# A change to a kernel

A Trainium2 kernel in raw Bass. Each change is traced through the code before it is run; then its result is given, and at the end why.

## The inputs

From the reference program:

~~~python
kernel_name = 'mk_decoder_preln_d1_seqx_r4_7cb0f6'
~~~

The reference program's inputs, by name, type and shape:

~~~text
x: float32 [2, 1024, 256]
ctx_768: float32 [2, 77, 192]
L0_attn_Wq: float32 [256, 256]
L0_attn_bq: float32 [256]
L0_attn_Wk: float32 [256, 256]
L0_attn_bk: float32 [256]
L0_attn_Wv: float32 [256, 256]
L0_attn_bv: float32 [256]
L0_attn_Wo: float32 [256, 256]
L0_attn_bo: float32 [256]
L0_attn_Wrf: float32 [1, 16, 16, 64]
L0_xattn_Wq: float32 [256, 256]
L0_xattn_bq: float32 [256]
L0_xattn_Wk: float32 [192, 256]
L0_xattn_bk: float32 [256]
L0_xattn_Wv: float32 [192, 256]
L0_xattn_bv: float32 [256]
L0_xattn_Wo: float32 [256, 256]
L0_xattn_bo: float32 [256]
L0_ffn_w_q: float32 [256, 512]
L0_ffn_w_k: float32 [256, 512]
L0_ffn_w_gate: float32 [256, 64]
L0_ffn_value_experts: float32 [8, 8, 256, 64]
L0_ffn_output_experts: float32 [8, 8, 64, 256]
~~~

## The kernel

This version passes the check below. Parts that the changes do not touch are left out, as marked.

~~~python
import concourse.bass as bass
from concourse import mybir
from contextlib import ExitStack
def decoder_layer(nc: bass.Bass, d, out: bass.AP):
    fp32 = mybir.dt.float32
    fp32r = mybir.dt.float32r
    bf16 = mybir.dt.bfloat16
    u32 = mybir.dt.uint32
    ALU = mybir.AluOpType
    ACT = mybir.ActivationFunctionType
    AX = mybir.AxisListType
    ACROSS_MAX = bass.bass_isa.ReduceOp.max
    P = 128
    B, S, D = d["x"].shape
    TT = S // P
    CH = 512
    NC = S // CH
    TC = CH // P
    DA = D // P
    HALF = P // 2
    H1, HD1, NF = 16, 16, 64
    V1W = HD1 + 1
    PAIRS1 = H1 // 2
    WIN = 3 * 2 * V1W
    FIRST_SUMS = H1 // 2 + 2
    EPS_LN = 1e-5
    H2, HD2 = 8, 32
    DCP, SKV = d["ctxT"].shape[0], d["ctxT"].shape[2] // B
# ... lines 29 to 39 left out
    HK = H3 * HD3
    G = H3 * E3
    BLOCKS = [(c, j) for c in range(NC) for j in range(TC * (c + 1))]
    NB = len(BLOCKS)
    NEP = E3 * PAIRS3
    RING = 4
    LAG = 2
    SLOTS = 2
    MASKS = 4
    SUMMED = [(0, 0), (0, 1), (0, 2), (1, 0), (1, 1), (0, 3), (1, 2), (1, 3)]
    SUMMED += [(e, p) for e in range(2, E3) for p in range(PAIRS3)]
    LAST_OF = {e: max(n for n, (x, _) in enumerate(SUMMED) if x == e) for e in range(E3)}
    GW = G + H3
    ctx = ExitStack()
    with ctx:
        def sb(name, shape, dt=fp32):
            return ctx.enter_context(nc.sbuf_tensor(name, shape, dt))
        X = sb("X", [P, B, TT, D])
        WkT, WqT, WvT, WoT = (sb(n, [P, DA, D]) for n in ("WkT", "WqT", "WvT", "WoT"))
        W0 = sb("W0", [P, DA, H1 // DA * NF])
        W2q, W2o = sb("W2q", [P, DA, D]), sb("W2o", [P, DA, D])
        Wg = sb("Wg", [P, DA, 96])
# ... lines 62 to 64 left out
        wide_hi, wide_lo = (sb(n, [P, DA, S], fp32r) for n in ("wide_hi", "wide_lo"))
        cols = sb("cols", [P, 8])
        rows = sb("rows", [P, 3, D])
        const = sb("const", [P, 2 * P + 96 + G + E3])
# ... lines 69 to 74 left out
        neg = sb("neg", [P, 2, P], bf16)
        kblk = sb("kblk", [P, B, DA, 4 * SKV])
        vblk = sb("vblk", [P, B, K2C, WIDE2])
        xT = sb("xT", [P, DA, S])
# ... lines 79 to 84 left out
        shift = sb("shift", [P, 4, 1])
        top = sb("top", [P, 2, H1])
        rc = sb("rc", [P, 2, H1])
        N1_at = lambda k: min(max(0, k - 1), PAIRS1 - 3) * 2 * V1W
        REGION = 15968
        region = sb("region", [P, REGION])
        at = [0]
        def view(words):
            v = region[:, at[0]:at[0] + words]
            at[0] += words
            assert at[0] <= REGION, at
            return v
        W2k = view(2 * D)[0:DCP].rearrange("p (i n) -> p i n", i=2)
        W2v = view(2 * D)[0:DCP].rearrange("p (i n) -> p i n", i=2)
        ctxT = view(2 * B * SKV)[0:DCP].rearrange("p (i n) -> p i n", i=2)
        bv2 = view(D)
        neg_f = view(2 * P).rearrange("p (i s) -> p i s", i=2)
        at[0] = (TT - 1) * H1 * NF
        v2 = view(B * H2 * V2W)[0:SKV].rearrange("p (b h w) -> p b h w", b=B, h=H2)
        at[0] = 0
        E1 = view(TT * H1 * NF).rearrange("p (t n) -> p t n", t=TT)
        kqT = view(DA * S).rearrange("p (a s) -> p a s", a=DA)
        phi_all = view(2 * H1 * NF)
        phi = phi_all.rearrange("p (i n) -> p i n", i=2)
        kk = phi_all.rearrange("p (a s) -> p a s", a=DA)
        V1_all = view((TT - 1) * H1 * V1W + (PAIRS1 - 1) * 2 * V1W + WIN)
        V1 = V1_all[:, 0:TT * H1 * V1W].rearrange("p (t h w) -> p t h w", t=TT, h=H1)
        mk_all = view(TT * H1)
        mk = mk_all.rearrange("p (t h) -> p t h", t=TT)
        ak_all = view(TT * H1)
        ak = ak_all.rearrange("p (t h) -> p t h", t=TT)
        ak_top = view(H1)
        k_max = view(H1)
        N1w = view(PAIRS1 * WIN).rearrange("p (k w) -> p k w", k=PAIRS1)
        at[0] = 0
        N1T = view(CH)
        at[0] = 5 * 1024
        cx = view(2 * D).rearrange("p (i n) -> p i n", i=2)
        cxT = view(2 * DA * P).rearrange("p (i a s) -> p i a s", i=2, a=DA)
        phT = view(2 * H1 * NF).rearrange("p (i n) -> p i n", i=2)
        at[0] = 0
        V3 = view(TT * PAIRS3 * 3 * HD3).rearrange("p (t a k) -> p t a k", t=TT, a=PAIRS3)
        V3_heads = V3.rearrange("p t a (i k) -> p t a i k", i=3)[:, :, :, 0:3:2, :]
        V3_ones = V3[:, :, :, HD3:2 * HD3]
        oT = view(PAIRS3 * S).rearrange("p (a s) -> p a s", a=PAIRS3)
        shared = at[0]
        PT = view(RING * CH).rearrange("p (n s) -> p n s", n=RING)
        after = at[0]
        at[0] = shared
        g3, gw, one = (view(TT * G).rearrange("p (t h e) -> p t h e", t=TT, h=H3) for _ in range(3))
        gidx = view(TT * H3).rearrange("p (t h) -> p t h", t=TT)
        at[0] = after
        raw = view(2 * S).rearrange("p (i s) -> p i s", i=2)
        masks = raw.rearrange("p i s -> p (i s)").bitcast(bf16).rearrange("p (n s) -> p n s", n=MASKS)
# ... lines 139 to 149 left out
        hot_rows = nc.dram_tensor("hot_rows", (B, G, S), bf16, kind="Internal").ap()
        gate_rows = nc.dram_tensor("gate_rows", (B, H3, S), fp32, kind="Internal").ap()
        halves_kept = nc.dram_tensor("halves_kept", (2 * E3, 2, P, 4 * D), fp32, kind="Internal").ap()
        ps = ctx.enter_context(nc.psum_tensor("ps", [P, 8, CH], fp32))
        PER = dict(
# ... lines 155 to 170 left out
        sem = {n: ctx.enter_context(nc.semaphore(n)) for n in PER}
        (const_in, cols_in, rows_in, kv_in, side_in, wk_in, shift_made, x_next, front_in, later_in, w3_in, expert_in,
         v2_placed, stored, cleared, blocks_clear, casts, w3_hi, w3_lo, c2k_ps, c2v_ps, c2k_sb, c2v_sb, dve_step) = (
            ctx.enter_context(nc.semaphore(n)) for n in (
                "const_in", "cols_in", "rows_in", "kv_in", "side_in", "wk_in", "shift_made", "x_next", "front_in", "later_in",
                "w3_in", "expert_in", "v2_placed", "stored", "cleared", "blocks_clear", "casts", "w3_hi", "w3_lo",
                "c2k_ps", "c2v_ps", "c2k_sb", "c2v_sb", "dve_step"))
        rows_kept, gates_in = (ctx.enter_context(nc.semaphore(n)) for n in ("rows_kept", "gates_in"))
        x_in = [ctx.enter_context(nc.semaphore(f"x_in{i}")) for i in range(TT // 2)]
        mask_in = [ctx.enter_context(nc.semaphore(f"mask_in{i}")) for i in range(MASKS)]
        piece_kept, piece_in = ([ctx.enter_context(nc.semaphore(f"{n}{i}")) for i in range(SLOTS)]
                                for n in ("piece_kept", "piece_in"))
        block = ctx.enter_context(nc.Block())
        def until(eng, name, b, k):
            if b * PER[name] + k > 0:
                eng.wait_ge(sem[name], b * PER[name] + k)
        SETUP = 7
        LOADS_KV, LOADS_SIDE, LOADS_FRONT, LOADS_LATER = 3, 2, 3, 4
        N1_RUNS = [(0, 1, 0), (1, PAIRS1 - 1, 2 * V1W), (PAIRS1 - 1, PAIRS1, 4 * V1W)]
        PIECES = 2 * E3
        V2_RUNS = [(h, max(h * SKV, c * P), min((h + 1) * SKV, (c + 1) * P), c)
                   for c in range(K2C) for h in range(FIRST2[c], FIRST2[c] + HEADS2[c])]
        SPLIT_AT = (3, 8)
        ROUND_AT = {(5, 4): 0, (5, 6): 1, (5, 8): 2, (5, 10): 3, (6, 6): 4, (7, 6): 5}
        PARTS = [(p, c * CH, (c + 1) * CH) for p in range(PAIRS3) for c in range(NC)]
        PARTS[-1:] = [(PAIRS3 - 1, CH, CH + CH // 2), (PAIRS3 - 1, CH + CH // 2, S)]
        NORMALISED_AFTER = (0, 1, 4)
        STATS_AT = {3 * t + 6: t for t in range(TT)}
        APPLY_AT = {3 * t + 8: t for t in range(TT)}
        TURN_AT = {3 * t + 9: t for t in range(TT)}
        SQUARES_AT = {1: range(0, 2), 2: range(2, 6), 5: range(6, 10), 6: range(10, 14), 7: range(14, 16)}
        QUERIES_AT = {3: (0,), 4: (1,), 7: (2, 3)}
        OFFSET = (0, 10)
        VALUES_AT = OFFSET[1] + TT + 1
        LAST = VALUES_AT + TT
        GATES_AT, GATE_BANK = (VALUES_AT + 2, VALUES_AT + 5), (6, 5)
        SCORES = [(t, c) for t in range(TT) for c in range(t // TC + 1)]
        SCORES_AT = {3: (0, 1, 2), 4: (3, 4), 5: (5, 6), 6: (7, 8), 7: (9, 10), 8: (11,)}
        MAX_ROW_AT = 9
        PROJECT_AT = (3, 5, 7, 10)
        BY_SCALAR = 5
        SUM_BANK = (3, 7)
        MAX_BANKS = 3
        max_bank = lambda h, m: ((4, 5, 7) if h == 0 else (0, 1, 2))[m % MAX_BANKS]
        PROJECT_FIRST, SCORES_FIRST = 4 * TT, 5 * TT + 4
        ENDS = [sum(TC * (k + 1) for k in range(c + 1)) for c in range(NC)]
        def row_bank(b, a, t):
            return 7 if a else 3 if b else 2 + t % 2
        def due(s, lag):
            return [(a, s - OFFSET[a] - lag) for a in range(2) if 0 <= s - OFFSET[a] - lag < TT]
        def piece_used(eng, b, q):
            if q < E3:
                until(eng, "val_ps", b, (q + 1) * TT)
            else:
                until(eng, "mo_used", b, LAST_OF[q - E3] + 1)
        def piece_here(eng, b, q):
            if b == 0 and q < E3:
                until(eng, "piece_lo", 0, q + 1)
            else:
                eng.wait_ge(piece_in[q % SLOTS], 32 * ((b * PIECES + q - E3) // SLOTS + 1))
        @block.sync
        def _(sp):
# ... lines 233 to 238 left out
            for w, n in ((W2k, "W2k"), (W2v, "W2v"), (ctxT, "ctxT")):
                sp.dma_start(w, d[n]).then_inc(kv_in, 16)
            sp.dma_start(WkT[:, :, :], d["WkT"]).then_inc(wk_in, 16)
            sp.dma_start(cols[:, :], d["cols"]).then_inc(cols_in, 16)
            for w, n in ((bv2, "bv2"), (neg_f, "neg_f")):
                sp.dma_start(w, d[n]).then_inc(side_in, 16)
            sp.dma_start(rows[:, :, :], d["rows"]).then_inc(rows_in, 16)
            for w, n in ((W0, "W0"), (WvT, "WvT"), (WqT, "WqT")):
                sp.dma_start(w[:, :, :], d[n]).then_inc(front_in, 16)
            for w, n in ((WoT, "WoT"), (W2q, "W2q"), (W2o, "W2o"), (Wg, "Wg")):
                sp.dma_start(w[:, :, :], d[n]).then_inc(later_in, 16)
# ... lines 250 to 253 left out
            for h, r0, r1, c in V2_RUNS:
                w0 = (h - FIRST2[c]) * V2W
                sp.dma_start(vblk[r0 - c * P:r1 - c * P, :, c, w0:w0 + V2W],
                             v2[r0 - h * SKV:r1 - h * SKV, :, h, :]).then_inc(v2_placed, 16)
            sp.wait_ge(w3_lo, 1)
            sp.dma_start(expert[:, :], d["W3k"]).then_inc(w3_in, 16)
            sp.wait_ge(w3_lo, 2)
            def keep_rows(b):
                until(sp, "gT_a", b, 1)
                sp.dma_start(hot_rows[b], hot_T).then_inc(rows_kept, 16)
                sp.dma_start(gate_rows[b], gate_T).then_inc(rows_kept, 16)
            def fetch_piece(b, q):
                for half, w in enumerate((expert_hi, expert_lo)):
                    sp.dma_start(w[:, q % SLOTS, :].bitcast(fp32), halves_kept[q, half]
                                 ).then_inc(piece_in[q % SLOTS], 16)
            def fetch_mask(b, n):
                e, p = SUMMED[n]
                for i in range(2):
                    row = (2 * p + i) * E3 + e
                    sp.dma_start(masks[i * HALF:(i + 1) * HALF, n % MASKS, :],
                                 hot_rows[b, row:row + 1, :].broadcast_to([HALF, S])
                                 ).then_inc(mask_in[n % MASKS], 16)
# ... lines 276 to 326 left out
            def clear(what, value):
                pool.memset(what, value).then_inc(cleared, 1)
                cleared_so_far[0] += 1
                pool.wait_ge(cleared, cleared_so_far[0])
            clear(minus_half[:, :], -0.5)
            def piece_low(b, q):
                g = b * PIECES + q
                until(pool, "piece_hi", b, q + 1)
                pool.tensor_tensor(expert_lo[:, g % SLOTS, :], expert[:, :],
                                   expert_hi[:, g % SLOTS, :].bitcast(fp32), ALU.subtract
                                   ).then_inc(sem["piece_lo"], 1)
                until(pool, "piece_lo", b, q + 1)
            def queries_low(b, h):
                i, own = h % 2, HALF * (h % 2)
                until(pool, "qq_ready", b, 2 * h + 1)
                if h >= 2:
                    until(pool, "st_ps", b, (h - 1) * NB)
                pool.tensor_tensor(qx[i][own:own + HALF, :], raw[own:own + HALF, 0, :],
                                   qq[i][own:own + HALF, :].bitcast(fp32), ALU.subtract
                                   ).then_inc(sem["qx_ready"], 1)
                until(pool, "qx_ready", b, h + 1)
# ... lines 348 to 362 left out
                def add_bias(b, a, t):
                    until(pool, "xn_ready", b, a * TT + t + 1)
                    if b + a + t == 0:
                        pool.wait_ge(rows_in, 16)
                    pool.tensor_tensor(X[:, b, t, :], X[:, b, t, :], rows[:, 1 + a, :],
                                       ALU.add).then_inc(sem["bias_added"], 1)
                    until(pool, "bias_added", b, a * TT + t + 1)
                def norm_step(b, a, s):
                    if s < TT:
                        rstd_of(b, a, s)
                    if s and a < 2:
                        add_bias(b, a, s - 1)
# ... lines 375 to 432 left out
                def outputs_low(k):
                    p, c0, c1 = PARTS[k]
                    until(pool, "o_round", b, k + 1)
                    pool.tensor_tensor(o_lo(p)[:, c0:c1], oT[:, p, c0:c1], o_lo(p)[:, c0:c1].bitcast(fp32),
                                       ALU.subtract).then_inc(sem["o_lo_ready"], 1)
                    until(pool, "o_lo_ready", b, k + 1)
# ... lines 439 to 455 left out
        def _(act):
            def copy(dst, src, name):
                act.activation(dst, src, ACT.Copy).then_inc(sem[name], 1)
            def norm_apply(b, a, t):
                i, idx = t % 4, a * TT + t
                until(act, "shift_ready", b, idx + 1)
                if idx >= 2:
                    until(act, "xnT_ps", b, idx - 1)
                act.activation(xn[:, t % 2, :], X[:, b, t, :], ACT.Identity, bias=shift[:, i, 0:1],
                               scale=rstd[:, i, 0:1]).then_inc(sem["xn_ready"], 1)
            def norm_evac(b, a, t):
                until(act, "xnT_ps", b, a * TT + t + 1)
                if a == 2:
                    act.activation(wide_hi[:, :, t * P:(t + 1) * P],
                                   ps[:, 7, 0:D].rearrange("p (a s) -> p a s", a=DA), ACT.Copy)
                copy(xT[:, :, t * P:(t + 1) * P],
                     ps[:, row_bank(b, a, t), 0:D].rearrange("p (a s) -> p a s", a=DA), "xT_ready")
            def biased(dst, n, bank, col, ready, name, b):
                c, half = n // 2, n % 2
                until(act, ready, b, n + 1)
                act.activation(dst[:, half, c * CH:(c + 1) * CH], ps[:, bank + n % 2, :], ACT.Identity,
                               bias=cols[:, col + half:col + half + 1]).then_inc(sem[name], 1)
            def piece_high(b, q):
                g = b * PIECES + q
                act.wait_ge(expert_in, 16 * (g + 1))
                if SLOTS <= q < E3 + SLOTS:
                    piece_used(act, b, q - SLOTS)
                if q >= SLOTS:
                    act.wait_ge(piece_kept[q % SLOTS], 32 * (q // SLOTS))
                copy(expert_hi[:, g % SLOTS, :], expert[:, :], "piece_hi")
            for t in range(TT):
                if t < BY_SCALAR:
                    norm_apply(0, 0, t)
                if t:
                    norm_evac(0, 0, t - 1)
            norm_evac(0, 0, TT - 1)
            def cross_blocks(bb):
                for a in range(DA):
                    for h in range(4):
                        r, col = HD2 * h, (a * B + bb) * SKV
                        last = act.activation(kblk[r:r + HD2, bb, a, h * SKV:(h + 1) * SKV],
                                              ps[r:r + HD2, 7, col:col + SKV], ACT.Identity,
                                              bias=cols[r:r + HD2, 6 + a:7 + a])
                last.then_inc(c2k_sb, 1)
            act.wait_ge(cols_in, 16)
            act.wait_ge(blocks_clear, 2)
            act.wait_ge(c2k_ps, DA)
            for b in range(B):
                for n in range(2 * NC):
                    biased(kqT, n, 2, 2, "k_ps", "k_sb", b)
                until(act, "k_sb", b, 2 * NC)
                act.activation(kk, kqT, ACT.Square).then_inc(sem["kk_sb"], 1)
                for t in range(TT):
                    queries = QUERIES_AT.get(t, ())
                    for n in queries[:1]:
                        biased(kqT, n, 7 - n % 2, 0, "q_ps", "q_sb", b)
                    if t == TT - 1:
                        until(act, "ak_ready", b, 1)
                        act.activation(ak_all, ak_all, ACT.Exp).then_inc(sem["w_ready"], 1)
                    until(act, "fk_sub", b, t + 1)
                    act.activation(E1[:, t, :], E1[:, t, :], ACT.Exp).then_inc(sem["e_ready"], 1)
                    for n in queries[1:]:
                        biased(kqT, n, 7 - n % 2, 0, "q_ps", "q_sb", b)
                    if b == 0 and t < B:
                        cross_blocks(t)
                    if b == 0 and t in (0, 4):
                        i = t // 4
                        act.wait_ge(w3_in, 16 * (i + 1))
                        act.activation(W3_hi[:, i].rearrange("p a n -> p (a n)"), expert[:, :], ACT.Copy
                                       ).then_inc(w3_hi, 1)
                def gates(c):
                    until(act, "gate_ps", b, c + 1)
                    act.activation(g3[:, c * TC:(c + 1) * TC].rearrange("p t h e -> p (t h e)"),
                                   ps[:, GATE_BANK[c], 0:TC * G], ACT.Exp, scale=-1.0).then_inc(sem["gate_exp"], 1)
                def features_exp(a, t):
                    wide, scale = (H1 * NF, 1.0) if a == 0 else (K2, SCALE2)
                    until(act, "f_sub", b, a * TT + t + 1)
                    act.activation(phi[:, t % 2, 0:wide], phi[:, t % 2, 0:wide], ACT.Exp,
                                   scale=scale).then_inc(sem["f_exp"], 1)
                for s in range(LAST):
# ... lines 536 to 541 left out
                    for a, t in due(s, 1):
# ... lines 543 to 546 left out
                        if a == 0:
                            copy(phT[:, i, :], ps[:, 0:2, :].rearrange("p a s -> p (a s)"), "fT_sb")
                        else:
                            act.activation(phT[:, i, 0:CH], ps[:, 0, :], ACT.Copy)
                            copy(phT[0:K2L, i, CH:CH + P], ps[0:K2L, 1, 0:P], "fT_sb")
                    for a, t in due(s, 0):
                        if s != 1:
# ... lines 554 to 574 left out
                def qk_evac(p, n):
                    i, c = n // NC, n % NC
                    until(act, "qk_ps", b, p * 2 * NC + n + 1)
                    if p and n == 0:
                        until(act, "kst_ready", b, 4 * p)
                        until(act, "qx_ready", b, 2 * p)
                        until(act, "kx_ready", b, 2 * p)
                        until(act, "qq_ready", b, 4 * p)
                    act.activation(raw[:, i, c * CH:(c + 1) * CH], ps[:, 6, :], ACT.Copy,
                                   scale=(SCALE3, 1.0)[i]).then_inc(sem["qk_sb"], 1)
                def split(h, k):
                    i, own, oth = h % 2, HALF * (h % 2), HALF * (1 - h % 2)
                    if k == 0:
                        until(act, "qk_sb", b, (h // 2 + 1) * 2 * NC)
                        if h >= 2:
                            until(act, "st_ps", b, (h - 1) * NB)
                        copy(qq[i][own:own + HALF, :], raw[own:own + HALF, 0, :], "qq_ready")
                    elif k == 1:
                        copy(qq[i][oth:oth + HALF, :], raw[own:own + HALF, 0, :], "qq_ready")
                    else:
                        copy(kx[i][own:own + HALF, :], raw[own:own + HALF, 1, :], "kx_ready")
                def rounded(k):
                    p, c0, c1 = PARTS[k]
                    until(act, "oT_ready", b, k + 1)
                    copy(o_lo(p)[:, c0:c1], oT[:, p, c0:c1], "o_round")
                def spread_gates(p):
                    act.wait_ge(rows_kept, 32 * (b + 1))
                    until(act, "oT_ready", b, NC * p)
                    for i in range(2):
                        act.dma_start(gb[i * HALF:(i + 1) * HALF, :],
                                      gate_rows[b, 2 * p + i:2 * p + i + 1, :].broadcast_to([HALF, S])
                                      ).then_inc(gates_in, 16)
                def evacuate(h, c):
                    own, oth, cs = HALF * (h % 2), HALF * (1 - h % 2), slice(c * CH, (c + 1) * CH)
                    until(act, "av_used", b, h * NB + ENDS[c])
                    if h % 2 == 0 and h:
                        until(act, "oT_ready", b, (h // 2 - 1) * NC + c + 1)
                    copy(rden[own:own + HALF, cs], ps[oth:oth + HALF, SUM_BANK[c], :], "o_sb")
                    copy(oT[own:own + HALF, h // 2, cs], ps[own:own + HALF, SUM_BANK[c], :], "o_sb")
# ... lines 614 to 653 left out
        def _(dve):
            steps = [0]
            def step(ins):
                steps[0] += 1
                ins.then_inc(dve_step, 1)
                dve.wait_ge(dve_step, steps[0])
            def norm_stats(b, a, t):
                i, idx = t % 4, a * TT + t
                step(dve.bn_stats(st[:, t % 2, :], X[:, b, t, :]))
                if idx >= 4:
                    until(dve, "shift_ready", b, idx - 3)
                dve.bn_aggr(mv[:, i, :], st[:, t % 2, :]).then_inc(sem["var_ready"], 1)
            dve.memset(kblk[:, :, :, :], 0.0).then_inc(blocks_clear, 1)
            dve.memset(vblk[:, :, :, :], 0.0).then_inc(blocks_clear, 1)
            for t in range(TT):
# ... lines 669 to 671 left out
            for t in range(BY_SCALAR, TT):
                until(dve, "shift_ready", 0, t + 1)
                until(dve, "xn_ready", 0, t)
                until(dve, "xnT_ps", 0, t - 1)
                dve.tensor_scalar(xn[:, t % 2, :], X[:, 0, t, :], mv[:, t % 4, 0:1], rstd[:, t % 4, 0:1],
                                  ALU.subtract, ALU.mult).then_inc(sem["xn_ready"], 1)
            dve.wait_ge(const_in, 16)
            dve.wait_ge(side_in, 16 * LOADS_SIDE)
            dve.tensor_copy(ident_b[:, :], ident).then_inc(casts, 1)
            dve.tensor_copy(neg[:, :, :], neg_f).then_inc(casts, 1)
            step(dve.memset(v2[:, :, :, HD2:V2W], 1.0))
            for bb in range(B):
                dve.wait_ge(c2v_ps, bb + 1)
                dve.tensor_tensor(v2[:, bb, :, 0:HD2],
                                  ps[0:SKV, 6, bb * D:(bb + 1) * D].rearrange("p (h k) -> p h k", h=H2),
                                  bv2[0:SKV].rearrange("p (h k) -> p h k", h=H2),
                                  ALU.add).then_inc(c2v_sb, 1)
            for b in range(B):
                dve.memset(V1[:, :, :, HD1:V1W], 1.0).then_inc(sem["v_ones"], 1)
                dve.memset(V1_all[:, TT * H1 * V1W:], 1.0).then_inc(sem["v_ones"], 1)
                def key_weights():
                    until(dve, "kk_ps", b, 1)
                    step(dve.scalar_tensor_tensor(ak_all, ps[:, 6, 0:TT * H1], -0.5, mk_all, ALU.mult, ALU.add))
                    dve.tensor_reduce(ak_top, ak.rearrange("p t h -> p h t"), AX.X, ALU.max
                                      ).then_inc(sem["ak_top_ready"], 1)
                for t in range(TT):
                    f = ps[:, 2 - 2 * (t % 2):4 - 2 * (t % 2), :].rearrange("p g (a h f) -> p a g h f", a=DA, f=NF)
                    m4 = mk[:, t, :].rearrange("p (a g h) -> p a g h", a=DA, g=2)
                    e4 = E1[:, t, :].rearrange("p (a g h f) -> p a g h f", a=DA, g=2, f=NF)
                    until(dve, "fk_ps", b, t + 1)
                    for a in range(DA):
                        dve.tensor_reduce(m4[:, a], f[:, a], AX.X, ALU.max).then_inc(sem["mk_ready"], 1)
# ... lines 704 to 708 left out
                    for a in range(DA):
                        until(dve, "mk_ready", b, t * DA + a + 1)
                        last = dve.tensor_tensor(e4[:, a], f[:, a],
                                                 m4[:, a].unsqueeze(3).broadcast_to([P, 2, H1 // 4, NF]),
                                                 ALU.subtract)
                    last.then_inc(sem["fk_sub"], 1)
                    if t == TT - 1:
                        until(dve, "k_max_ready", b, 1)
                        dve.tensor_tensor(ak, ak, k_max.unsqueeze(1).broadcast_to([P, TT, H1]),
                                          ALU.subtract).then_inc(sem["ak_ready"], 1)
                    until(dve, "v_ps", b, t + 1)
                    dve.tensor_tensor(V1[:, t, :, 0:HD1],
                                      ps[:, 4 + t % 2, 0:D].rearrange("p (h k) -> p h k", h=H1),
                                      rows[:, 0, :].rearrange("p (h k) -> p h k", h=H1),
                                      ALU.add).then_inc(sem["v_sb"], 1)
                def gates(c):
                    ts = slice(c * TC, (c + 1) * TC)
                    g3f = g3[:, ts].rearrange("p t h e -> p (t h e)")
                    g3c, gwc, onec, hotc, gt, gi = (v[:, ts] for v in (g3, gw, one, hot, gtop, gidx))
# ... lines 728 to 746 left out
                def place_sums():
                    until(dve, "nT_ps", b, 1)
                    until(dve, "windows_clear", b, 1)
                    nT = ps[:, 5, :].rearrange("p (k w) -> p k w", w=HALF)
                    for k0, k1, w0 in N1_RUNS:
                        dve.tensor_copy(N1w[0:HALF, k0:k1, w0:w0 + V1W], nT[0:HALF, k0:k1, 0:V1W]
                                        ).then_inc(sem["n_blk"], 1)
                        dve.tensor_copy(N1w[HALF:P, k0:k1, w0 + V1W:w0 + 2 * V1W], nT[HALF:P, k0:k1, V1W:2 * V1W]
                                        ).then_inc(sem["n_blk"], 1)
                for s in range(LAST):
                    if s - 2 in GATES_AT:
                        gates(GATES_AT.index(s - 2))
                    for a, t in due(s, 0):
                        i = t % 2
                        H = (H1, H2)[a]
                        until(dve, "f_ps", b, a * TT + t + 1)
                        F = (NF, SKV)[a]
# ... lines 764 to 784 left out
                    for a, t in due(s, 2):
                        i = t % 2
                        H, HD, W = (H1, HD1, V1W) if a == 0 else (H2, HD2, V2W)
# ... lines 788 to 806 left out
                def split(h):
                    i, own, oth = h % 2, HALF * (h % 2), HALF * (1 - h % 2)
                    until(dve, "qk_sb", b, (h // 2 + 1) * 2 * NC)
                    if h >= 2:
                        until(dve, "st_ps", b, (h - 1) * NB)
                    dve.tensor_copy(kst[i][own:own + HALF, :], raw[own:own + HALF, 1, :]
                                    ).then_inc(sem["kst_ready"], 1)
                    until(dve, "kst_ready", b, 2 * h + 1)
                    dve.tensor_tensor(kst[i][oth:oth + HALF, :], raw[own:own + HALF, 1, :],
                                      kst[i][own:own + HALF, :].bitcast(fp32), ALU.subtract
                                      ).then_inc(sem["kst_ready"], 1)
                def maximum(h, m):
                    i, (t, c) = h % 2, SCORES[m]
                    if h >= 2 and m == 0:
                        until(dve, "mxT_ps", b, h - 1)
                    w, at_mx = min(CH, (t + 1) * P - c * CH), t if t < TC else t + TC * (c + 1)
                    until(dve, "s_ps", b, h * NB + m + 1)
                    dve.tensor_reduce(mx[:, i, at_mx:at_mx + 1], ps[:, max_bank(h, m), 0:w], AX.X, ALU.max
                                      ).then_inc(sem["s_max"], 1)
                    if m == NB - 1:
                        until(dve, "s_max", b, (h + 1) * NB)
                        dve.tensor_reduce(mx[:, i, TC:TT], mx[:, i, TT:2 * TT].rearrange("p (c t) -> p t c", c=NC),
                                          AX.X, ALU.max).then_inc(sem["tile_max"], 1)
                def max_row(h):
                    i, oth = h % 2, HALF * (1 - h % 2)
                    until(dve, "mxT_ps", b, h + 1)
                    if b == 0 and h < 2:
                        dve.wait_ge(cleared, SETUP)
                    dve.scalar_tensor_tensor(qx[i][oth:oth + TT, :].rearrange("p (t s) -> p t s", t=TT),
                                             ps[0:TT, 6, 0:P].unsqueeze(1).broadcast_to([TT, TT, P]), -1.0,
                                             ident[0:TT, 0:TT].unsqueeze(2).broadcast_to([TT, TT, P]),
                                             ALU.mult, ALU.mult).then_inc(sem["m_row"], 1)
                def inverted(k, c0, c1):
                    until(dve, "o_sb", b, 2 * (NC * (2 * PARTS[k][0] + 1) + c0 // CH) + 1)
                    step(dve.reciprocal(rden[:, c0:c1], rden[:, c0:c1]))
                def weighted(k):
                    p, c0, c1 = PARTS[k]
                    cs = slice(c0, c1)
                    if c0 == 0:
                        dve.wait_ge(gates_in, 32 * (b * PAIRS3 + p + 1))
                    step(dve.tensor_tensor(rden[:, cs], rden[:, cs], gb[:, cs], ALU.mult))
                    until(dve, "o_sb", b, 2 * (NC * (2 * p + 1) + c0 // CH + 1))
                    dve.tensor_tensor(oT[:, p, cs], oT[:, p, cs], rden[:, cs], ALU.mult
                                      ).then_inc(sem["oT_ready"], 1)
                def normalise(k):
                    inverted(k, *PARTS[k][1:])
                    weighted(k)
# ... lines 854 to 880 left out
                def masked(n):
                    p, i = SUMMED[n][1], n % 2
                    dve.wait_ge(mask_in[n % MASKS], 32 * ((b * NEP + n) // MASKS + 1))
                    if n < 2:
                        until(dve, "st_ps", b, (H3 - 1 + n) * NB)
                    else:
                        until(dve, "mo_used", b, n - 1)
                    dve.tensor_tensor(kst[i][:, :], oT[:, p, :], masks[:, n % MASKS, :], ALU.mult
                                      ).then_inc(sem["mo_hi_ready"], 1)
                    until(dve, "o_lo_ready", b, min(NC * (p + 1), len(PARTS) - 1) + p // (PAIRS3 - 1))
                    dve.tensor_tensor(qq[i][:, :], o_lo(p).bitcast(fp32), masks[:, n % MASKS, :], ALU.mult
                                      ).then_inc(sem["mo_lo_ready"], 1)
# ... lines 893 to 909 left out
        def _(pe):
            mm = pe.matmul
            def norm_transpose(b, a, t):
                idx = a * TT + t
                until(pe, "xn_ready", b, idx + 1)
                until(pe, "xT_ready", b, idx if b + a else idx - 1)
                for h in range(DA):
                    last = pe.transpose(ps[:, row_bank(b, a, t), h * P:(h + 1) * P],
                                        xn[:, t % 2, h * P:(h + 1) * P], ident)
                last.then_inc(sem["xnT_ps"], 1)
            def values(b, n):
# ... lines 921 to 928 left out
                elif n >= 4 + TT:
                    until(pe, "val_v", b, n - 3 - TT)
                rows_of, columns = slice(t * P, (t + 1) * P), lambda w, i: w[:, g % SLOTS, i * HK:(i + 1) * HK]
                parts = [(x, w, i) for i in range(DA)
                         for x, w in ((wide_hi, expert_hi), (wide_hi, expert_lo), (wide_lo, expert_hi))]
                for k, (x, w, i) in enumerate(parts):
                    last = mm(ps[:, n % 4, :], x[:, i, rows_of], columns(w, i),
                              start=(k == 0), stop=(k == len(parts) - 1))
                last.then_inc(sem["val_ps"], 1)
            def projection(n, bank, w, name):
                c, half = n // 2, n % 2
                for i in range(DA):
                    last = mm(ps[:, bank + n % 2, :], w[:, i, half * P:(half + 1) * P],
                              xT[:, i, c * CH:(c + 1) * CH], start=(i == 0), stop=(i == DA - 1))
                last.then_inc(sem[name], 1)
            def cross_keys(a):
                for i in range(2):
                    last = mm(ps[:, 7, a * B * SKV:(a + 1) * B * SKV], W2k[:, i, a * P:(a + 1) * P], ctxT[:, i, :],
                              start=(i == 0), stop=(i == 1))
                last.then_inc(c2k_ps, 1)
            def cross_values(bb):
                for i in range(2):
                    last = mm(ps[0:SKV, 6, bb * D:(bb + 1) * D], ctxT[:, i, bb * SKV:(bb + 1) * SKV], W2v[:, i, :],
                              start=(i == 0), stop=(i == 1))
                last.then_inc(c2v_ps, 1)
            pe.wait_ge(const_in, 16)
            for t in range(TT):
                norm_transpose(0, 0, t)
                if t == 2:
                    pe.wait_ge(kv_in, 16 * LOADS_KV)
                if 2 <= t < 2 + B:
                    cross_values(t - 2)
                if 2 + B <= t < 2 + B + DA:
                    cross_keys(t - 2 - B)
            pe.wait_ge(wk_in, 16)
            for b in range(B):
                until(pe, "xT_ready", b, TT)
                for n in range(2 * NC):
                    if n >= 2:
                        until(pe, "k_sb", b, n - 1)
                    projection(n, 2, WkT, "k_ps")
                until(pe, "k_sb", b, 2 * NC)
                if b == 0:
                    pe.wait_ge(c2v_sb, B)
                    pe.wait_ge(front_in, 16 * LOADS_FRONT)
                if b:
                    until(pe, "out_ready", b - 1, TC)
                for t in range(TT):
                    if t >= 2:
                        until(pe, "fk_sub", b, t - 1)
                    for a in range(DA):
                        for g in range(2):
                            r, wide = slice(g * HALF, (g + 1) * HALF), CH // 2
                            last = mm(ps[:, 2 - 2 * (t % 2) + g, a * wide:(a + 1) * wide],
                                      kqT[r, a, t * P:(t + 1) * P], W0[r, a, g * wide:(g + 1) * wide],
                                      start=True, stop=True)
                    last.then_inc(sem["fk_ps"], 1)
                    if t >= 2:
                        until(pe, "v_sb", b, t - 1)
                    for i in range(DA):
                        last = mm(ps[:, 4 + t % 2, 0:D], xT[:, i, t * P:(t + 1) * P], WvT[:, i, :],
                                  start=(i == 0), stop=(i == DA - 1))
                    last.then_inc(sem["v_ps"], 1)
                    if t == min(SQUARES_AT):
                        until(pe, "kk_sb", b, 1)
                    for m in SQUARES_AT.get(t, ()):
                        last = mm(ps[:, 6, m * 8:m * 8 + 96], kk[:, m % DA, m // DA * P:(m // DA + 1) * P],
                                  head_of, start=(m == 0), stop=(m == TT * DA - 1), skip_group_check=True)
                    if t == max(SQUARES_AT):
                        last.then_inc(sem["kk_ps"], 1)
                    for n in QUERIES_AT.get(t, ()):
                        if b + n == 0:
                            pe.wait_ge(c2k_sb, B)
                        until(pe, "q_sb", b, n)
                        projection(n, 7 - n % 2, WqT, "q_ps")
                until(pe, "fk_sub", b, TT - 1)
                if b == 0:
                    pe.wait_ge(later_in, 16 * LOADS_LATER)
                def gates(c):
                    until(pe, "xT_ready", b, 2 * TT + (c + 1) * TC)
                    until(pe, "cx_ready", b, 2 * TT)
                    if c:
                        until(pe, "var_ready", b, 3 * TT)
                    for t in range(TC):
                        for i in range(DA):
                            last = mm(ps[:, GATE_BANK[c], t * G:t * G + 96],
                                      xT[:, i, (c * TC + t) * P:(c * TC + t + 1) * P], Wg[:, i, :],
                                      start=(t + i == 0), stop=(t == TC - 1 and i == DA - 1), skip_group_check=True)
                    last.then_inc(sem["gate_ps"], 1)
                for s in range(LAST):
                    for a, t in due(s, 0):
                        if a == 0:
                            until(pe, "q_sb", b, 2 * (t // TC + 1))
                        else:
                            until(pe, "q2_sb", b, 2 * (t // TC + 1) if s <= TT + 5 else 2 * NC)
                            if t == 0:
                                pe.wait_ge(v2_placed, 16 * len(V2_RUNS))
                        until(pe, "f_sub", b, a * TT + t)
                        wide = (P * DA, 2 * SKV)[a]
                        for i in range(DA):
                            for g in range(2):
                                r, cols_of = slice(g * HALF, (g + 1) * HALF), slice(g * wide, (g + 1) * wide)
                                last = mm(ps[:, 2 + g, i * wide:(i + 1) * wide], kqT[r, i, t * P:(t + 1) * P],
                                          W0[r, i, cols_of] if a == 0 else kblk[r, b, i, cols_of],
                                          start=True, stop=True)
                        last.then_inc(sem["f_ps"], 1)
                    if s == 2:
# ... lines 1036 to 1111 left out
                def project(p, n):
                    which, c = n // NC, n % NC
                    until(pe, "qk_sb", b, p * 2 * NC + n)
                    if n in (0, 2 * NC - 1) and p:
                        until(pe, "m_row", b, 2 * p - 1 + (n > 0))
                    parts = [(w, x, i) for i in range(DA)
                             for w, x in ((W3_hi, wide_hi), (W3_lo, wide_hi), (W3_hi, wide_lo))]
                    for k, (w, x, i) in enumerate(parts):
                        last = mm(ps[:, 6, :], w[:, which, i, p * P:(p + 1) * P], x[:, i, c * CH:(c + 1) * CH],
                                  start=(k == 0), stop=(k == len(parts) - 1))
                    last.then_inc(sem["qk_ps"], 1)
# ... lines 1123 to 1138 left out
                def max_rows(h):
                    until(pe, "tile_max", b, h + 1)
                    until(pe, "qk_sb", b, min((h + 1) // 2 + 1, PAIRS3) * 2 * NC - (h % 2 and h + 1 < H3))
                    pe.transpose(ps[0:TT, 6, 0:P], mx[:, h % 2, 0:TT], ident).then_inc(sem["mxT_ps"], 1)
# ... lines 1143 to 1222 left out
def kernel(x, ctx_768, L0_attn_Wq, L0_attn_bq, L0_attn_Wk, L0_attn_bk, L0_attn_Wv, L0_attn_bv, L0_attn_Wo,
# ... lines 1224 to 1229 left out
    P = 128
    arr = lambda a: np.asarray(a)
    def halves(w):
        w = arr(w)
        return w.reshape(w.shape[0] // P, P, -1).transpose(1, 0, 2)
    x, c = arr(x), arr(ctx_768)
    B, S, D = x.shape
    DC = c.shape[2]
    f = x.dtype
    wrf = arr(L0_attn_Wrf)[0]
    H1, HD1, NF = wrf.shape
# ... lines 1241 to 1244 left out
    E, H, _, K = ve.shape
# ... lines 1246 to 1250 left out
    TT = S // P
    const = np.concatenate([
        np.eye(P), np.where(r // NF == k // NF, 1e-6, 0.0),
        (r // HD1 == np.arange(96)[None, :]), (r % (H * E) == np.arange(H * E)[None, :]),
        np.tile(np.arange(E)[None, :], (P, 1))], axis=1).astype(f)
# ... lines 1256 to 1276 left out
    for name, a in data.items():
        a = np.ascontiguousarray(a)
        arrays[f"in_{name}"] = a
        d[name] = nc.dram_tensor(f"in_{name}", a.shape, mybir.dt.from_np(a.dtype), kind="ExternalInput").ap()
    out = nc.dram_tensor("out_0", (B, S, D), mybir.dt.from_np(x.dtype), kind="ExternalOutput").ap()
# ... lines 1282 to 1285 left out
~~~

## The check

Each version is built for the chip and then run in the instruction-level simulator with its race detector on. The run must end, and the outputs must be finite and agree with the reference within bounds. A version can fail by a data race, a semaphore race, a deadlock, NaN or inf, wrong values, a read of memory that it has not written, or a refusal by the build. The simulator fills memory that was never written with NaN and refuses most reads of bytes that still belong to an earlier tile.

## Change 1, to the kernel above

~~~diff
--- before.py
+++ after.py
@@ -94,6 +94,7 @@
             at[0] += words
             assert at[0] <= REGION, at
             return v
+        at[0] = TC * H1 * NF
         W2k = view(2 * D)[0:DCP].rearrange("p (i n) -> p i n", i=2)
         W2v = view(2 * D)[0:DCP].rearrange("p (i n) -> p i n", i=2)
         ctxT = view(2 * B * SKV)[0:DCP].rearrange("p (i n) -> p i n", i=2)
@@ -215,7 +216,7 @@
         PROJECT_FIRST, SCORES_FIRST = 4 * TT, 5 * TT + 4
         ENDS = [sum(TC * (k + 1) for k in range(c + 1)) for c in range(NC)]
         def row_bank(b, a, t):
-            return 7 if a else 3 if b else 2 + t % 2
+            return 7 if a else 3 if b else 4 + t % 2
         def due(s, lag):
             return [(a, s - OFFSET[a] - lag) for a in range(2) if 0 <= s - OFFSET[a] - lag < TT]
         def piece_used(eng, b, q):
@@ -488,21 +489,24 @@
                     norm_apply(0, 0, t)
                 if t:
                     norm_evac(0, 0, t - 1)
+                if t == TC:
+                    act.wait_ge(cols_in, 16)
+                    for n in range(2):
+                        biased(kqT, n, 0, 2, "k_ps", "k_sb", 0)
             norm_evac(0, 0, TT - 1)
-            def cross_blocks(bb):
-                for a in range(DA):
-                    for h in range(4):
-                        r, col = HD2 * h, (a * B + bb) * SKV
-                        last = act.activation(kblk[r:r + HD2, bb, a, h * SKV:(h + 1) * SKV],
-                                              ps[r:r + HD2, 7, col:col + SKV], ACT.Identity,
-                                              bias=cols[r:r + HD2, 6 + a:7 + a])
-                last.then_inc(c2k_sb, 1)
-            act.wait_ge(cols_in, 16)
             act.wait_ge(blocks_clear, 2)
             act.wait_ge(c2k_ps, DA)
+            for a in range(DA):
+                for h in range(4):
+                    r = HD2 * h
+                    last = act.activation(kblk[r:r + HD2, :, a, h * SKV:(h + 1) * SKV],
+                                          ps[r:r + HD2, 7, a * B * SKV:(a + 1) * B * SKV]
+                                          .rearrange("p (b s) -> p b s", b=B), ACT.Identity,
+                                          bias=cols[r:r + HD2, 6 + a:7 + a])
+            last.then_inc(c2k_sb, 1)
             for b in range(B):
-                for n in range(2 * NC):
-                    biased(kqT, n, 2, 2, "k_ps", "k_sb", b)
+                for n in range(0 if b else 2, 2 * NC):
+                    biased(kqT, n, 0, 2, "k_ps", "k_sb", b)
                 until(act, "k_sb", b, 2 * NC)
                 act.activation(kk, kqT, ACT.Square).then_inc(sem["kk_sb"], 1)
                 for t in range(TT):
@@ -516,8 +520,6 @@
                     act.activation(E1[:, t, :], E1[:, t, :], ACT.Exp).then_inc(sem["e_ready"], 1)
                     for n in queries[1:]:
                         biased(kqT, n, 7 - n % 2, 0, "q_ps", "q_sb", b)
-                    if b == 0 and t < B:
-                        cross_blocks(t)
                     if b == 0 and t in (0, 4):
                         i = t // 4
                         act.wait_ge(w3_in, 16 * (i + 1))
@@ -681,7 +683,7 @@
             dve.tensor_copy(neg[:, :, :], neg_f).then_inc(casts, 1)
             step(dve.memset(v2[:, :, :, HD2:V2W], 1.0))
             for bb in range(B):
-                dve.wait_ge(c2v_ps, bb + 1)
+                dve.wait_ge(c2v_ps, B)
                 dve.tensor_tensor(v2[:, bb, :, 0:HD2],
                                   ps[0:SKV, 6, bb * D:(bb + 1) * D].rearrange("p (h k) -> p h k", h=H2),
                                   bv2[0:SKV].rearrange("p (h k) -> p h k", h=H2),
@@ -952,37 +954,49 @@
                               start=(i == 0), stop=(i == 1))
                 last.then_inc(c2v_ps, 1)
             pe.wait_ge(const_in, 16)
-            for t in range(TT):
+            def key_projection(b, n):
+                until(pe, "xT_ready", b, (n // 2 + 1) * TC)
+                if n >= 2:
+                    until(pe, "k_sb", b, n - 1)
+                projection(n, 0, WkT, "k_ps")
+            def key_features(b, t):
+                until(pe, "k_sb", b, 2 * NC if t else 2)
+                if t >= 2:
+                    until(pe, "fk_sub", b, t - 1)
+                for a in range(DA):
+                    for g in range(2):
+                        r, wide = slice(g * HALF, (g + 1) * HALF), CH // 2
+                        last = mm(ps[:, 2 - 2 * (t % 2) + g, a * wide:(a + 1) * wide],
+                                  kqT[r, a, t * P:(t + 1) * P], W0[r, a, g * wide:(g + 1) * wide],
+                                  start=True, stop=True)
+                last.then_inc(sem["fk_ps"], 1)
+            for t in range(TC):
                 norm_transpose(0, 0, t)
-                if t == 2:
-                    pe.wait_ge(kv_in, 16 * LOADS_KV)
-                if 2 <= t < 2 + B:
-                    cross_values(t - 2)
-                if 2 + B <= t < 2 + B + DA:
-                    cross_keys(t - 2 - B)
             pe.wait_ge(wk_in, 16)
+            for n in range(2):
+                key_projection(0, n)
+            for t in range(TC, TC + 2):
+                norm_transpose(0, 0, t)
+            pe.wait_ge(kv_in, 16 * LOADS_KV)
+            for bb in range(B):
+                cross_values(bb)
+            for a in range(DA):
+                cross_keys(a)
+            for t in range(TC + 2, TT):
+                norm_transpose(0, 0, t)
+            pe.wait_ge(front_in, 16 * LOADS_FRONT)
+            key_features(0, 0)
             for b in range(B):
-                until(pe, "xT_ready", b, TT)
-                for n in range(2 * NC):
-                    if n >= 2:
-                        until(pe, "k_sb", b, n - 1)
-                    projection(n, 2, WkT, "k_ps")
-                until(pe, "k_sb", b, 2 * NC)
+                for n in range(0 if b else 2, 2 * NC):
+                    key_projection(b, n)
                 if b == 0:
+                    until(pe, "xT_ready", 0, TT)
                     pe.wait_ge(c2v_sb, B)
-                    pe.wait_ge(front_in, 16 * LOADS_FRONT)
-                if b:
+                else:
                     until(pe, "out_ready", b - 1, TC)
                 for t in range(TT):
-                    if t >= 2:
-                        until(pe, "fk_sub", b, t - 1)
-                    for a in range(DA):
-                        for g in range(2):
-                            r, wide = slice(g * HALF, (g + 1) * HALF), CH // 2
-                            last = mm(ps[:, 2 - 2 * (t % 2) + g, a * wide:(a + 1) * wide],
-                                      kqT[r, a, t * P:(t + 1) * P], W0[r, a, g * wide:(g + 1) * wide],
-                                      start=True, stop=True)
-                    last.then_inc(sem["fk_ps"], 1)
+                    if b + t:
+                        key_features(b, t)
                     if t >= 2:
                         until(pe, "v_sb", b, t - 1)
                     for i in range(DA):
@@ -998,7 +1012,7 @@
                         last.then_inc(sem["kk_ps"], 1)
                     for n in QUERIES_AT.get(t, ()):
                         if b + n == 0:
-                            pe.wait_ge(c2k_sb, B)
+                            pe.wait_ge(c2k_sb, 1)
                         until(pe, "q_sb", b, n)
                         projection(n, 7 - n % 2, WqT, "q_ps")
                 until(pe, "fk_sub", b, TT - 1)
~~~

### Trace

1. The hunks in order.
 - Region: W2k, W2v, ctxT, bv2 and neg_f start at word TC·H1·NF instead of 0.
 - `row_bank(0, 0, t)`: banks 4/5 instead of 2/3.
 - ACT prologue: `cols_in` and `biased` for n=0,1 from banks 0/1 at t==4.
 - `cross_blocks` becomes one loop over all b, with one `c2k_sb` increment, before the batch loop. ACT k evacuation moves to banks 0/1.
 - DVE: the `c2v_ps` wait becomes B.
 - PE: `key_projection` and `key_features`; projections 0,1 and features of tile 0 move into the prologue; cross products are grouped; `wk_in` and `front_in` are awaited earlier.
 - PE: the `c2k_sb` wait becomes 1.

2. Region. TT=8, H1·NF=1024, so the base is 4096. D=256 gives W2k 4096–4608, W2v 4608–5120, then ctxT, bv2 (256) and neg_f (256). B·SKV fits a bank part in `cross_keys` (DA·B·SKV ≤ 512), so ctxT is at most 512 words and the end is at most 6144. v2 starts at 7168 and kqT at 8192. Does the early kqT write hit loaded operands? No: kqT covers 8192–10240.
 E1[:, 4] starts at 4096. Its DVE writer waits `fk_ps` 5. PE issues tile 4's features after the cross products that read W2k, W2v and ctxT, and the Trainium skill's TensorE page says matmuls start and complete in program order. bv2 and neg_f are read by DVE earlier, and DVE's own waits on later DVE instructions cover those reads: the `dve_step` wait after the v2 memset for neg_f, the `mk_ready` wait for bv2. The E1[:, 7] against v2 guard lies among unprinted lines and neither side moved.

3. Prologue cycle test, PE against ACT. PE: transposes 0..3, `wk_in`, projection 0 waiting `xT_ready` 4. ACT at t=4: `norm_apply(4)` needs `xnT_ps` 3; `norm_evac(3)` raises `xT_ready` to 4; only then does `biased` wait `k_ps` 1 and 2. PE supplies both without a `k_sb` wait, since n<2. Transpose 4 needs `xn_ready` 5 and `xT_ready` 3. Transpose 5 needs `xn_ready` 6 from DVE, which waits `xn_ready` 5 and `xnT_ps` 4. Transpose 6 needs `xT_ready` 5, from ACT's t=5 trip after the two `biased` calls. Every wait is fed by something earlier.

4. Does the rest of the prologue close? PE waits `kv_in` (loaded before wk on sync), does the cross products, transposes 6 and 7, `front_in`, then `key_features(0, 0)` with `k_sb` 2. ACT after `norm_evac(7)` waits `blocks_clear` 2, cleared by DVE at its start, and `c2k_ps` 2, raised before transpose 6. It then takes n=2,3, which PE issues after `xT_ready` 8 and `k_sb` 1, 2. DVE waits `c2v_ps` 2, increments `c2v_sb` twice, and reaches `fk_ps` 1. PE's `c2v_sb` wait depends on none of DVE's feature work. No cycle appears.

5. Batch 0 banks. Transposes use 4/5; transpose t reuses a bank after `xT_ready` t-1, the evacuation of t-2. Projections use 0/1; n=2 into bank 0 waits `k_sb` 1 and n=3 waits `k_sb` 2. Features of tile 0 use 2/3, untouched before. Features of tile 1 use 0/1 after `k_sb` 4. The first V product writes bank 4 after `until(pe, "xT_ready", 0, TT)`. These are separate from cross banks 6 and 7, so no two engines meet in a bank.

6. Bank 6: both `cross_values` groups now finish before DVE reads, by `c2v_ps` B, and squares come after `c2v_sb` B. The second group's start clears bits, not data, and the first group is finished. Bank 7: ACT waits `c2k_ps` 2; query n=0 into bank 7 waits `c2k_sb` 1, carried by ACT's last of eight activations on a FIFO queue. One increment meets the wait of 1. No other printed wait uses `c2k_sb`.

7. The new cross activation: output kblk[32 partitions, B, SKV], input a 32-partition bank slice viewed as (b s). Shapes match, starts are 0/32/64/96, bias is a [32,1] column after `cols_in`. The former column `(a * B + bb) * SKV` is the same element. Legal, and the same values.

8. Features of tile 0 with only `k_sb` 2: they read kqT columns 0..127 of both halves. n=0 and n=1 both have c=0 and write columns 0..511 of halves 0 and 1. Complete. W0 is covered by `front_in`. `fk_ps` still counts one per tile, because `if b + t` skips only tile (0,0).
 ACT's Square waits `k_sb` 4 and covers the whole kqT. Query evacuations overwrite chunk 0 from t=3 on, following PE's features of tiles 0..3 through `q_ps`; chunk 1 follows tile 7.

9. Batch 1, the projections. `key_projection(1, 0)` waits `xT_ready` for four tiles and reads only columns 0..511, which is chunk 0. n=2 waits for eight. Bank 3, where batch-1 transposes go, is then free before features of tile 0, as n=3 carries the full count. kqT overlays oT (words 6144–10240). Could ACT overwrite oT while masking still reads it? `k_ps` comes from PE after its expert-output products in program order, and those consume the masked operands made from oT, so the earlier chunk wait opens no gap there.

10. Banks 0/1 in batch 1. Previously projections wrote 2/3 ahead of `until(pe, "out_ready", b - 1, TC)`, and the first writes to 0/1 came after it. Now projections write 0/1 before that wait. Can batch 0's output sums still be unread in 0 or 1? The output matmuls and their evacuation are in unprinted lines. Eight tiles of 256 fp32 columns fill four banks. Bank 3 takes batch-1 transposes and bank 2 took the old unguarded projection, so outputs live among 0, 1 and 4–7. The wait for TC=4 directly precedes V into 4/5, squares into 6 and queries into 7, which fits outputs in 4–7 but does not prove it. Other earlier users of 0/1 (values, scores) have their reads consumed before the masked products. No printed line shows a conflict.

11. Weighing. The prologue orders, counts and operands close. The riskiest new access is the batch-1 key projection into banks 0/1 ahead of `out_ready`; no printed line proves it safe, and the bank layout suggests outputs sit in 4–7. Should that be otherwise, a data race or PSUM conflict would come first. The riskiest printed access, features of tile 0 before the second key chunk, closes with `until(pe, "k_sb", b, 2 * NC if t else 2)`. The forecast is a pass.

Verdict before the run: it passes the check (chance of passing: 71 in 100).

### Result

The version passed the check. It also gave the right result on a Trainium2 chip.

## Why change 1 passed

A near version failed with a data race:

~~~text
PsumBankConflict: PSUM bank conflict (core 0): DVE READ(ps) and the earlier PE WRITE(ps) both use PSUM bank 6, partitions 0-31, and nothing orders them: the earlier instruction is PE instruction #20 and engine DVE is only synchronized with PE instructions through #18.
Prior Instruction I-5108 :  PE Matmult out=[dt.float32@ps_set+3328:[[4096, 77], [1, 256]]] in=[dt.float32@region_set+4864:[[15968, 96], [1, 256]], dt.float32@region_set+5351:[[15968, 96], [1, 77]]] start_tensor_calc=False stop_tensor_calc=True tile_size=(128, 128) tile_position=(0, 0)  update:S[c2v_ps]++1
[cut]
~~~

From that version to this one:

~~~diff
--- before.py
+++ after.py
@@ -684,5 +684,5 @@
             step(dve.memset(v2[:, :, :, HD2:V2W], 1.0))
             for bb in range(B):
-                dve.wait_ge(c2v_ps, bb + 1)
+                dve.wait_ge(c2v_ps, B)
                 dve.tensor_tensor(v2[:, bb, :, 0:HD2],
                                   ps[0:SKV, 6, bb * D:(bb + 1) * D].rearrange("p (h k) -> p h k", h=H2),
~~~

The place that breaks most easily is PSUM bank 6. `cross_values(bb)` writes both batches' products into `ps[0:SKV, 6, bb * D:(bb + 1) * D]`, and DVE adds `bv2` from the same bank. The change now issues the `cross_values` calls back to back, where a `norm_transpose` used to stand between them.

With `dve.wait_ge(c2v_ps, bb + 1)`, DVE may read the first batch's columns while PE still writes the second's. The near version's message shows this: DVE READ against a PE Matmult at `ps_set+3328`, which is 6·512 + 256, so bank 6 and `bb` = 1; the instruction carries `S[c2v_ps]++1` and `stop_tensor_calc=True`, the last matmul of the second product. DVE was synchronized only through PE #18, and that matmul is #20.

`dve.wait_ge(c2v_ps, B)` makes both products complete before either read. The rule comes from the message and from the Trainium skill's PSUM page: two engines may not use one bank and quadrant unordered, even at disjoint columns.

The older wait also stands in the kernel before the change. There another wait ordered the first batch's read: DVE comes to it after `until(dve, "xnT_ps", 0, t - 1)` at t = 7, which needs the transpose of tile 5, and PE issued both `cross_values` calls before that transpose. The change issues them after it, so only the `c2v_ps` wait is left to order the read.

The trace in hindsight. Step 6 decided it: it names `c2v_ps` B as what separates DVE's reads from the second product in bank 6. Step 11 instead ranked the batch-1 projection into banks 0/1 as riskiest. That doubt, from step 10, rested on left-out output lines and a guess at the bank layout; the pass settles that the checker found no conflict there. Step 9's claim about oT also rested on left-out lines for the expert-output products.

To carry over. When PE writes that share a PSUM bank and quadrant, and that PE issues with no wait for the read between them, are moved past work that another engine waits for, check that another engine's first read of that bank waits for the last of those writes, not only for the write of its own columns.
